# A change to a kernel

A Trainium2 kernel in raw Bass. Each change is traced through the code before it is run; then its result is given, and at the end why.

## The inputs

The reference program's inputs, by name, type and shape:

~~~text
x: float32 [2, 64, 1024]
ctx_4096: float32 [2, 1024, 1024]
L0_xattn_x1_scale: float32 [1]
L0_xattn_x1_zp: float32 [1]
L0_xattn_x2_scale: float32 [1]
L0_xattn_x2_zp: float32 [1]
L0_attn_wq: float32 [1024, 1024]
L0_attn_bq: float32 [1024]
L0_attn_wk: float32 [1024, 256]
L0_attn_bk: float32 [256]
L0_attn_wv: float32 [1024, 256]
L0_attn_bv: float32 [256]
L0_ffn_A: float32 [64, 16, 1024]
L0_ffn_B: float32 [64, 1024, 16]
L0_ffn_Wr: float32 [64, 1024]
L1_xattn_affine_w: float32 [16]
L1_xattn_affine_b: float32 [1]
L1_attn_Wq: float32 [1024, 1024]
L1_attn_Wk: float32 [1024, 256]
L1_attn_Wv: float32 [1024, 256]
L1_attn_Wo: float32 [1024, 1024]
L1_ffn_route_w: float32 [8, 1024]
L1_ffn_A: float32 [8, 16, 1024]
L1_ffn_Bw: float32 [8, 1024, 16]
~~~

## The kernel

This version passes the check below. Parts that the changes do not touch are left out, as marked.

~~~python
from contextlib import ExitStack
import numpy as np
import concourse.bass as bass
from concourse import mybir
F32 = mybir.dt.float32
BF16 = mybir.dt.bfloat16
U32 = mybir.dt.uint32
ALU = mybir.AluOpType
ACT = mybir.ActivationFunctionType
AX = mybir.AxisListType
P = 128
NB = 2
S = 64
D = 1024
KT = D // P
HALF = 512
H, KV, DH = 32, 8, 32
DKV = KV * DH
NPTS = 1024
NN = 16
TILES = NB * NPTS // P
KROWS = 24
FEAT = 56
LO, HI = 128, 8
EXPERTS, RANK = 64, 16
EXP1 = 8
SCALING0 = 2.0
QMAX = 255.0
QMID = 128.0
EPS = 1e-5
ATTN_SCALE = float(1.0 / np.sqrt(np.float32(DH)))
# ... lines 32 to 44 stand in the diff
def shape_constants():
    c = np.zeros((P, C_ALL), np.float32)
    c[:, C_ID:C_ID + P] = np.eye(P, dtype=np.float32)
    half = DH // 2
    inv = (1.0 / np.float32(10000.0) ** (np.arange(half, dtype=np.float32) / np.float32(half))).astype(np.float32)
    pos = (np.arange(P) % S).astype(np.float32)
    ang = (pos[:, None] * inv[None, :]).astype(np.float32)
    c[:, C_COS:C_COS + DH] = np.tile(np.cos(ang), (1, 2))
# ... lines 53 to 62 left out
def build(nc, A, out):
    with ExitStack() as ctx:
        sems = {}
        def sem(name):
            if name not in sems:
                sems[name] = ctx.enter_context(nc.semaphore(name))
            return sems[name]
        def sb(name, shape, dt=F32):
            return ctx.enter_context(nc.sbuf_tensor(name, shape, dt))
# ... lines 72 to 76 left out
        xn = sb("xn", [P, D])
        xnT = sb("xnT", [P, D])
        bufX = sb("bufX", [P, 2048])
        bufY = sb("bufY", [P, 2048])
        bufZ = sb("bufZ", [P, 1280])
        vsb = sb("vsb", [P, NB, DKV])
        hi_bits = sb("hi_bits", [P, 3, TILES * NN], U32)
# ... lines 84 to 86 left out
        cst = sb("cst", [P, C_ALL])
        scal = sb("scal", [P, 24])
        sc2 = sb("sc2", [P, 16])
        stats = sb("stats", [P, 4, 6])
        mv = sb("mv", [P, 2])
        rstd = sb("rstd", [P, 3])
        negm = sb("negm", [P, 1])
        smx = sb("smx", [P, H])
        sden = sb("sden", [P, H])
        v8 = sb("v8", [P, 4, 8])
        idx = sb("idx", [P, TILES, NN], U32)
        lof = sb("lof", [P, TILES * NN])
        loT = sb("loT", [P, len(GROUPS), P], BF16)
# ... lines 100 to 111 stand in the diff
        maskb = cst[:, C_MASK:C_MASK + S]
        lof_bits = lof[:, :].bitcast(U32)
        iota8 = cst[:, C_IOTA:C_IOTA + HI]
        pcol = cst[:, C_PCOL:C_PCOL + 1]
        idle_pat = cst[:, C_ID:C_ID + P].bitcast(BF16)
        s1, z1, s2, z2 = (scal[:, i:i + 1] for i in range(4))
        r1, r2, d1, d2, ss = (sc2[:, i:i + 1] for i in range(5))
        banks = ctx.enter_context(nc.psum_tensor("banks", [P, 4 * NPTS], F32))
# ... lines 120 to 122 left out
        bank = [pair[i // 2][:, (i % 2) * HALF:(i % 2 + 1) * HALF] for i in range(8)]
# ... lines 124 to 129 left out
        Wq1 = ard[:, :].rearrange("p (k n) -> p k n", k=KT)
        W0 = are[:, :].rearrange("p (k n) -> p k n", k=KT)
        Wkv1 = are[:, 8192:12288].rearrange("p (k n) -> p k n", k=KT)
        LOb = [are[:, 0:8192].bitcast(BF16), ring[:, :].bitcast(BF16)]
# ... lines 134 to 143 left out
        bias = bufY[0:1, 0:1536]
        c1T = xnT[:, :].bitcast(BF16).rearrange("p (k b m) -> p k b m", k=KT, b=NB)
        xnTk = xnT[:, :].rearrange("p (k m) -> p k m", k=KT)
        qT = bufZ[:, 0:1024].rearrange("p (c m) -> p c m", c=8)
        kTt = bufZ[:, 1024:1280].rearrange("p (a m) -> p a m", a=2)
        PT = bufX[:, :].rearrange("p (r c m) -> p r c m", r=4, c=4)
        PT_AT = (0, 3, 1, 2)
# ... lines 151 to 161 stand in the diff
        pts = bufX[:, 0:3 * w].rearrange("p (q m) -> p q m", q=3)
        left = bufX[:, 3 * w:6 * w].rearrange("p (q m) -> p q m", q=3)
        ptp = bufX[:, 6 * w:14 * w].bitcast(BF16)[:, 0:15 * w].rearrange("p (t q m) -> p t q m", t=5, q=3)
        feat = bufX[:, D:D + w * FEAT].rearrange("p (m f) -> p m f", m=w)
        FEAT_PAIR = (3, 1)
        w1T = knn_rows[:, 0:KT * (EXP1 + P)].rearrange("p (k n) -> p k n", k=KT)
        def layer_weights(l):
            if l == 0:
                return (lambda k, h: W0[:, k, h * HALF:(h + 1) * HALF], lambda k: W0[:, k, D:D + DKV],
                        lambda k: W0[:, k, D + DKV:D + 2 * DKV])
            return (lambda k, h: Wq1[:, k, h * HALF:(h + 1) * HALF], lambda k: Wkv1[:, k, 0:DKV],
                    lambda k: Wkv1[:, k, DKV:2 * DKV])
# ... lines 174 to 178 left out
        def _(sp):
            def load(dst, src, name):
                sp.dma_start(dst, src).then_inc(sem(name), 16)
# ... lines 182 to 186 left out
            sp.wait_ge(sem("ld_cst"), 16)
# ... lines 188 to 195 left out
            sp.wait_ge(sem("ctx_quant"), 5)
# ... lines 197 to 200 left out
            for i in range(4):
                sp.wait_ge(sem("prep_filled"), 4 * i + 4)
                load(slot[i].rearrange("p (k n) -> p k n", k=16),
                     A["L0_ffn_B"].rearrange("k (p i) r -> p k (i r)", i=8)[:, 16 * i:16 * i + 16, :], f"ld_b{i}")
            sp.wait_ge(sem("qkv_done"), 1)
            load(Wkv1[:, :, 0:DKV], A["L1_attn_Wk"].rearrange("(k p) n -> p k n", p=P), "ld_wk")
            load(Wkv1[:, :, DKV:2 * DKV], A["L1_attn_Wv"].rearrange("(k p) n -> p k n", p=P), "ld_wv")
            sp.wait_ge(sem("stats_ready"), 3)
# ... lines 209 to 211 left out
            def low_rows(i):
                t0, t1 = GROUPS[i]
                b, r = t0 // 8, slice((t0 % 8) * NN, (t0 % 8) * NN + (t1 - t0) * NN)
                sp.wait_ge(sem("loT_ready"), i + 1)
                sp.dma_start(lo_scratch[b, r, :], loT[0:(t1 - t0) * NN, i, :]).then_inc(sem("flat_done"), 16)
                sp.wait_ge(sem("flat_done"), 16 * (i + 1))
                sp.wait_ge(sem("prep_filled"), 24 + 8 * b)
                for q in range(t0 // 2, t1 // 2):
                    c = q % 4
                    load(LOb[b][:, 4096 * c:4096 * c + 4096],
                         lo_scratch[b, 32 * c:32 * c + 32, :].rearrange("p n -> (p n)").partition_broadcast(P), f"row_done{q}")
            low_rows(0)
            sp.wait_ge(sem("h0_filled"), 2)
# ... lines 225 to 231 stand in the diff
                sp.dma_start(out_v[:, h * HALF:(h + 1) * HALF], xout[:, h * HALF:(h + 1) * HALF]).then_inc(sem("stored"), 16)
            sp.wait_ge(sem("stored"), 32)
        @block.tensor
        def _(pe):
            mm, tp = nc.tensor.matmul, nc.tensor.transpose
            def dist(t):
                b, u, n4 = t // 8, (t // 4) % 2, t % 4
# ... lines 239 to 243 left out
                elif t:
                    pe.wait_ge(sem("dist_free"), t - 1 if t in (14, 15) else t)
# ... lines 246 to 248 left out
                m.then_inc(sem("dist_ready"), 1)
            def hold_clock(n, bk, low=0):
                for _ in range(n):
                    mm(bank[bk][low:P, 0:2 * P], idle_pat[:, low:P], idle_pat[:, :], start=True, stop=True)
# ... lines 253 to 256 left out
            def transpose_x(n):
                for h in range(2):
                    pe.wait_ge(sem("xn_ready"), 2 * NORM_OF[n] + h + 1)
# ... lines 260 to 262 left out
            def prep(g, bk):
# ... lines 264 to 268 left out
                for q in range(4):
                    if g < 16:
                        k, c = 2 * j + q // 2, q % 2
                        src = slot[s][:, c * D + k * P:c * D + (k + 1) * P]
                    else:
                        o = (g % 2) * HALF + q * P
                        src = permuted[(g - 16) // 2][:, o:o + P]
# ... lines 276 to 281 left out
            def add_bias(g):
                k0, n = ((0, HALF), (HALF, HALF), (D, DKV), (D + DKV, DKV))[g]
                mm(qkv_out[g], onesr[:, :], bias[:, k0:k0 + n], start=True, stop=False)
            def transpose_low(i):
                t0, t1 = GROUPS[i]
                pe.wait_ge(sem("lo_ready"), i + 1)
# ... lines 288 to 299 stand in the diff
                        m = tp(bank[4 + a][:, c * P:(c + 1) * P], bufX[:, (4 * a + c) * P:(4 * a + c + 1) * P], ident)
                    m.then_inc(sem("qT_filled"), 1)
                def scores(u):
                    a, rp = u // 2, u % 2
                    pe.wait_ge(sem("qkT_ready"), 5 + a)
# ... lines 305 to 318 left out
                def values(u):
                    a, rp = u // 2, u % 2
                    pe.wait_ge(sem("v_ready"), 8)
# ... lines 322 to 333 left out
                def heads_transposed(a):
                    pe.wait_ge(sem("heads_ready"), a + 1)
                    for c in range(4):
                        m = tp(bank[0 if a else 4][:, c * P:(c + 1) * P], xn[:, (4 * a + c) * P:(4 * a + c + 1) * P], ident)
                    m.then_inc(sem("oT_filled"), 1)
                def out_projection(h, cs):
                    for c in cs:
# ... lines 341 to 363 stand in the diff
                values(0)
                values(1)
                scores(2)
                heads_transposed(0)
# ... lines 368 to 381 left out
            def first_attention():
                wq, wk, wv = layer_weights(0)
                def project(g, w, filled, loaded, at=()):
                    pe.wait_ge(sem(loaded), 16)
                    for k in range(KT):
                        if k in at:
                            dist(at[k])
                        m = mm(qkv_out[g], xnTk[:, k, :], w(k), start=False, stop=(k == KT - 1))
                    m.then_inc(sem(filled), 1)
                def queries_transposed(h):
                    pe.wait_ge(sem("rope_done"), 2 + h)
# ... lines 393 to 423 left out
                pe.wait_ge(sem("rope_done"), 1)
                for a in range(2):
                    m = tp(bank[6][:, a * P:(a + 1) * P], bufX[:, D + a * P:D + (a + 1) * P], ident)
                m.then_inc(sem("kT_filled"), 1)
# ... lines 428 to 431 left out
                pe.wait_ge(sem("qkT_ready"), 3)
                for r in range(4):
                    scores(r)
                pe.wait_ge(sem("v_ready"), 4)
# ... lines 436 to 466 left out
            pe.wait_ge(sem("xnT_ready"), 4)
# ... lines 468 to 496 left out
            pe.wait_ge(sem("stats_ready"), 2)
# ... lines 498 to 503 left out
            pe.wait_ge(sem("xnT_ready"), 6)
# ... lines 505 to 507 left out
            pe.wait_ge(sem("xnT_ready"), 8)
# ... lines 509 to 521 left out
            pe.wait_ge(sem("loT_ready"), 1)
# ... lines 523 to 534 left out
            for h in range(2):
                for c in range(KT):
                    if (h, c) in ((0, 1),):
                        dist({(0, 1): 15}[h, c])
                    if (h, c) == (0, 1):
                        transpose_low(1)
# ... lines 541 to 575 stand in the diff
                    for k in range(4):
                        o = (4 * (i % 2) + k) * P
                        m = tp(bk[:, k * P:(k + 1) * P], (a1raw if i < 2 else permuted[8])[:, o:o + P], ident)
                else:
# ... lines 580 to 605 stand in the diff
            pe.wait_ge(sem("f1_evac"), 5)
            pe.wait_ge(sem("xnT_ready"), 12)
            for k in range(KT):
                m = mm(bank[6][:, 0:EXP1 + P], xnTk[:, k, :], w1T[:, k, :], start=(k == 0), stop=(k == KT - 1))
# ... lines 610 to 612 left out
            tp(bank[7][:, 0:P], xn[:, 0:P], ident).then_inc(sem("whT_filled"), 1)
# ... lines 614 to 618 left out
        def _(act):
            cp = nc.scalar.copy
# ... lines 621 to 626 left out
            def permute(u):
                if u < 8:
                    if u % 2 == 0:
                        act.wait_ge(sem(f"ld_b{u // 2}"), 16)
                    src = slot[u // 2][:, 1024 * (u % 2):1024 * (u % 2) + 1024].rearrange("p (k i r) -> p i k r", k=8, i=8)
                else:
                    src = b1raw.rearrange("p k i r -> p i k r")
                cp(permuted[u].rearrange("p (i k r) -> p i k r", i=8, k=8), src).then_inc(sem("perm_ready"), 1)
            def evac_prep(g, bk):
                act.wait_ge(sem("prep_filled"), g + 1)
                s, j = (g // 4) % 4, g % 4
                if g < 16:
                    dst = AT[:, 2 * j:2 * j + 2, 256 * s:256 * s + 256]
                    src = bank[bk][:, :].rearrange("p (k n) -> p k n", k=2)
                else:
                    dst = BT[:, 2 * s + j // 2, (j % 2) * HALF:(j % 2 + 1) * HALF]
                    src = bank[bk][:, :]
                cp(dst, src).then_inc(sem("prep_evac"), 1)
            def first_attention():
                def evac_queries(h):
                    act.wait_ge(sem("qT_filled"), h + 1)
                    cp(bufZ[:, h * HALF:(h + 1) * HALF], bank[2 + h][:, :]).then_inc(sem("qkT_ready"), 1)
                def exponentials(r):
                    act.wait_ge(sem("scores_shifted"), r + 1)
                    p = bufY[:, r * HALF:(r + 1) * HALF]
                    nc.scalar.activation(p, p, ACT.Exp, scale=ATTN_SCALE).then_inc(sem("probs_ready"), 1)
                def evac_probs(r):
                    act.wait_ge(sem("PT_filled"), r + 1)
                    cp(bufX[:, r * HALF:(r + 1) * HALF], bank[2 + r][:, :]).then_inc(sem("PT_ready"), 1)
                act.wait_ge(sem("kT_filled"), 1)
                cp(bufZ[:, D:D + 2 * P], bank[6][:, 0:2 * P]).then_inc(sem("qkT_ready"), 1)
                evac_queries(0)
                act.wait_ge(sem("qkv_done"), 1)
                for b in range(NB):
                    for dup in range(2):
                        cp(vsb[S * dup:S * dup + S, b, :], bank[7][S * b:S * b + S, 0:DKV]).then_inc(sem("v_ready"), 1)
                evac_queries(1)
                act.wait_ge(sem("wrT_filled"), 1)
                cp(wrT[:, :, :].rearrange("p k e -> p (k e)"), bank[6][:, :]).then_inc(sem("wrT_ready"), 1)
# ... lines 666 to 680 left out
            def load(dst, src, name):
                act.dma_start(dst, src).then_inc(sem(name), 16)
# ... lines 683 to 699 left out
            nc.scalar.activation(quant_x, xn[:, :], ACT.Relu, bias=z1, scale=r1).then_inc(sem("x_quant"), 1)
# ... lines 701 to 703 left out
            for h in range(2):
                act.wait_ge(sem("xnT_filled"), h + 1)
                for b in range(NB):
                    src = bank[2 + h][:, :].rearrange("p (k m) -> p k m", k=4)[:, :, S * b:S * b + S]
                    cp(c1T[:, 4 * h:4 * h + 4, b, S * b:S * b + S], src).then_inc(sem("xnT_ready"), 1)
            for i in range(3, 7):
                scale_ctx(i)
            def column_sums(b):
                act.wait_ge(sem("xattn0_filled"), b + 1)
                o, s = S * b, S * (1 - b)
                for h in range(2):
                    nc.scalar.activation(bufX[o:o + S, h * HALF:(h + 1) * HALF], bank[4 + 2 * b + h][s:s + S, :],
                                         ACT.Copy, scale=sc2[s:s + S, 2:3]).then_inc(sem("colsum_ready"), 1)
# ... lines 717 to 722 left out
            def evac_stage(n):
                for h in range(2):
                    act.wait_ge(sem("xnT_filled"), 2 * n + h + 1)
                    cp(xnT[:, h * HALF:(h + 1) * HALF], bank[2 + h][:, :]).then_inc(sem("xnT_ready"), 1)
# ... lines 727 to 731 left out
            def evac_low(i):
                n = (GROUPS[i][1] - GROUPS[i][0]) * NN
                act.wait_ge(sem("loT_filled"), i + 1)
                bk, o = LOW_AT[i]
                nc.scalar.activation(loT[0:n, i, :], bank[bk][0:n, o:o + P], ACT.Copy, bias=-ONE_ULP)\
                    .then_inc(sem("loT_ready"), 1)
            act.wait_ge(sem("route_top"), 1)
            nc.scalar.activation(rt[:, 256:320], rt[:, 0:64], ACT.Exp, bias=rstd[:, 2:3]).then_inc(sem("route_exp"), 1)
# ... lines 740 to 748 left out
            for h in range(2):
                act.wait_ge(sem("hgT_filled"), h + 1)
                cp(xnT[:, h * HALF:(h + 1) * HALF], bank[2 + h][:, :]).then_inc(sem("hgT_ready"), 1)
            act.wait_ge(sem("ld_f1"), 48)
# ... lines 753 to 778 stand in the diff
            def exponentials(u):
                act.wait_ge(sem("scores_shifted"), 4 + u + 1)
                p = bufY[:, u * HALF:(u + 1) * HALF]
                nc.scalar.activation(p, p, ACT.Exp, scale=ATTN_SCALE).then_inc(sem("probs_ready"), 1)
            def evac_probs(u):
                act.wait_ge(sem("PT_filled"), 4 + u + 1)
                cp(bufX[:, PT_AT[u] * HALF:(PT_AT[u] + 1) * HALF].rearrange("p (r m) -> p r m", r=2),
                   half_of(u)).then_inc(sem("PT_ready"), 1)
# ... lines 787 to 799 stand in the diff
            evac_probs(1)
            queries(1)
            evac_heads(0)
            for u in (2, 3):
# ... lines 804 to 809 left out
            cp(xnTk[:, 0, :], bank[7][:, 0:P]).then_inc(sem("whT_ready"), 1)
        @block.vector
        def _(dve):
            v = nc.vector
            chain = [0]
            def link(ins):
                chain[0] += 1
                ins.then_inc(sem("dve_chain"), 1)
                dve.wait_ge(sem("dve_chain"), chain[0])
            def statistics(h, view=None):
                return v.bn_stats(stats[:, h, :], x[:, h * HALF:(h + 1) * HALF] if view is None else view)
            def aggregate(n, parts=2):
                v.bn_aggr(mv[:, :], stats[:, 0:parts, :]).then_inc(sem("stats_ready"), 1)
                dve.wait_ge(sem("stats_ready"), n + 1)
                v.tensor_scalar(negm[:, :], mv[:, 0:1], -1.0, None, ALU.mult).then_inc(sem("mean_ready"), 1)
            def normalise(n, meanwhile=None, parts=2):
                v.bn_aggr(mv[:, :], stats[:, 0:parts, :]).then_inc(sem("stats_ready"), 1)
                if meanwhile:
                    meanwhile()
                dve.wait_ge(sem("rstd_ready"), n + 1)
                for h in range(2):
                    c = slice(h * HALF, (h + 1) * HALF)
                    ins = v.tensor_scalar(xn[:, c], x[:, c], mv[:, 0:1], rstd[:, 0:1], ALU.subtract, ALU.mult)
                    ins.then_inc(sem("xn_ready" if n else "xn_normal"), 1)
                return ins
            def first_max(t):
                dve.wait_ge(sem("dist_ready"), t + 1)
# ... lines 837 to 840 left out
            def take_out(t):
                if t:
                    dve.wait_ge(sem("tile_done"), t)
                v.match_replace(knn_d[:, :], v8[:, 0, :], dist_of(t)[:, :], LOWEST).then_inc(sem("dist_free"), 1)
            def second_max(t):
                dve.wait_ge(sem("dist_free"), t + 1)
                v.max(v8[:, 1, :], knn_d[:, :]).then_inc(sem("max_done"), 1)
            def second_index(t):
                dve.wait_ge(sem("max_done"), 2 * t + 2)
                v.max_index(idx[:, t, 8:16], v8[:, 1, :], knn_d[:, :]).then_inc(sem("tile_done"), 1)
# ... lines 851 to 863 left out
            def index_parts(i):
# ... lines 865 to 867 left out
                dve.wait_ge(sem("tile_done"), t1)
                v.tensor_scalar(lof_bits[:, c], ib, LO - 1, ONE_ULP_BITS, ALU.bitwise_and, ALU.bitwise_or)\
                    .then_inc(sem("lo_ready"), 1)
            def high_bits():
                dve.wait_ge(sem("tile_done"), TILES)
                for s in range(3):
                    v.tensor_scalar(hi_bits[:, s, :], idx[:, :, :].rearrange("p t k -> p (t k)"), LO * HI >> (s + 1), None,
                                    ALU.bitwise_and).then_inc(sem("hi_bits_set"), 1)
            def onehot(q):
                b, c = q // 4, q % 4
# ... lines 878 to 884 stand in the diff
                dst = flat.rearrange("p (j r d) -> p r j d", j=g, d=DH)
                a = prod.rearrange("p (j r d) -> p r j d", j=g, d=DH)
                def table(t, w):
                    return t.unsqueeze(1).unsqueeze(1).to_broadcast([P, nr, g, w])
                v.tensor_tensor(a, ps, table(cosb, DH), ALU.mult)
                v.tensor_tensor(dst[:, :, :, 0:hd], ps[:, :, :, hd:DH], table(sinb[:, 0:hd], hd), ALU.mult)
                link(v.tensor_tensor(dst[:, :, :, hd:DH], ps[:, :, :, 0:hd], table(sinb[:, hd:DH], hd), ALU.mult))
                v.tensor_tensor(flat, flat, prod, ALU.add).then_inc(sem("rope_done"), 1)
            def first_attention():
                dve.wait_ge(sem("k_filled"), 1)
                rope(bank[6][:, 0:DKV], D, 1)
                search(24, 29)
                for h in range(2):
                    dve.wait_ge(sem("q_filled"), h + 1)
# ... lines 899 to 909 left out
                for r in range(4):
                    dve.wait_ge(sem("probs_ready"), r + 1)
                    ins = v.tensor_reduce(sdv[:, r], bufY[:, r * HALF:(r + 1) * HALF].rearrange("p (a j m) -> p a j m", a=2, j=4),
# ... lines 913 to 916 left out
                for n in range(2):
# ... lines 918 to 920 left out
                    for u in range(2):
                        b = bank[(2 if n else 6) + u].rearrange("p (a n g d) -> p n a g d", a=2, n=2, g=4)[:, n]
                        for a in range(2):
                            ins = v.tensor_tensor(ov[:, a, :, u, :], b[:, a], rd[:, a, :, u].unsqueeze(2).to_broadcast([P, 4, DH]),
                                                  ALU.mult)
                    link(ins)
                    xs, xh = (t[:, :].rearrange("p (a n m) -> p n a m", a=2, n=2)[:, n] for t in (x, xn))
                    link(v.tensor_tensor(xs, xs, xh, ALU.add))
                    for a in range(2):
                        ins = v.bn_stats(stats[:, 2 * n + a, :], xs[:, a])
                link(ins)
            def features():
# ... lines 933 to 939 left out
                v.tensor_tensor(ptp[:, 2], left[:, :, :], ptp[:, 1], ALU.subtract).then_inc(sem("parts_ready"), 1)
# ... lines 941 to 946 left out
            def quantiser():
                dve.wait_ge(sem("scal_spread"), 1)
                link(v.tensor_copy(scal[:, 0:4], bank[4][:, 0:4]))
                v.reciprocal(sc2[:, 0:1], s1).then_inc(sem("scal_ready"), 1)
                v.reciprocal(sc2[:, 1:2], s2).then_inc(sem("scal_ready"), 1)
                v.tensor_scalar(sc2[:, 2:3], z1, -1.0, QMID, ALU.mult, ALU.add).then_inc(sem("scal_ready"), 1)
                v.tensor_scalar(sc2[:, 3:4], z2, -1.0, QMID, ALU.mult, ALU.add).then_inc(sem("scal_ready"), 1)
                v.tensor_tensor(sc2[:, 4:5], s1, s2, ALU.mult).then_inc(sem("scal_ready"), 1)
# ... lines 955 to 965 left out
            def sums():
                dve.wait_ge(sem("totals_filled"), 1)
                v.scalar_tensor_tensor(out=sc2[:, 6:7], in0=d1, scalar=float(D), in1=bank[2][:, 0:1],
                                       op0=ALU.mult, op1=ALU.add).then_inc(sem("totals_read"), 1)
# ... lines 970 to 977 left out
            for b in range(NB):
                dve.wait_ge(sem("xattn0_filled"), b + 1)
                o = S * b
                for h in range(2):
                    dve.wait_ge(sem("colsum_ready"), 2 * b + h + 1)
                    ins = v.scalar_tensor_tensor(out=bufX[o:o + S, D + h * HALF:D + (h + 1) * HALF],
                                                 in0=bank[4 + 2 * b + h][o:o + S, :], scalar=sc2[o:o + S, 7:8],
                                                 in1=bufX[o:o + S, h * HALF:(h + 1) * HALF], op0=ALU.add, op1=ALU.add)
                    if b:
                        link(ins)
                        xs = x[:, h * HALF:(h + 1) * HALF]
                        link(v.scalar_tensor_tensor(out=xs, in0=bufX[:, D + h * HALF:D + (h + 1) * HALF], scalar=ss,
                                                    in1=xs, op0=ALU.mult, op1=ALU.add))
                        ins = statistics(h)
                if b == 0:
                    ins.then_inc(sem("sum0_free"), 1)
# ... lines 994 to 999 left out
            v.tensor_scalar(wsel[:, 16:24], cst[:, C_SELJ:C_SELJ + 8], sc2[:, 8:9], None, ALU.mult)\
                .then_inc(sem("wsel_ready"), 1)
# ... lines 1002 to 1011 left out
            v.tensor_scalar(rstd[:, 2:3], v8[:, 2, 0:1], -1.0, None, ALU.mult).then_inc(sem("route_top"), 1)
# ... lines 1013 to 1022 left out
            for h in range(2):
                dve.wait_ge(sem("h0_filled"), h + 1)
                if h == 0:
                    dve.wait_ge(sem("xnT_ready"), 8)
# ... lines 1027 to 1037 left out
            for h in range(2):
                if h:
                    search(72, 75)
                    second_max(TILES - 1)
                    second_index(TILES - 1)
                    index_parts(3)
                dve.wait_ge(sem("ffn0_filled"), h + 1)
                xv = x[:, h * HALF:(h + 1) * HALF]
                ins = v.scalar_tensor_tensor(out=xv, in0=bank[6 + h][:, :], scalar=sc2[:, 11:12], in1=xv, op0=ALU.mult, op1=ALU.add)
# ... lines 1047 to 1091 stand in the diff
                pd = bufY[:, u * HALF:(u + 1) * HALF].rearrange("p (c m) -> p c m", c=8)
                mx = rt[:, 8 * u:8 * u + 8]
                link(v.tensor_tensor(pd.rearrange("p (r j) m -> p r j m", r=2), half_of(u).rearrange("p r (j m) -> p r j m", j=4),
                                     maskb.unsqueeze(1).unsqueeze(1).to_broadcast([P, 2, 4, S]), ALU.add))
# ... lines 1096 to 1098 left out
            def divide(a):
                for u in (2 * a, 2 * a + 1):
                    dve.wait_ge(sem("probs_ready"), 4 + u + 1)
                    ins = v.tensor_reduce(sden[:, 8 * u:8 * u + 8], bufY[:, u * HALF:(u + 1) * HALF].rearrange("p (c m) -> p c m", c=8),
                                          AX.X, ALU.add)
                link(ins)
                link(v.reciprocal(smx[:, 16 * a:16 * a + 16], sden[:, 16 * a:16 * a + 16]))
                dve.wait_ge(sem("attn_filled"), 3 + a)
                v.tensor_tensor(xn[:, a * HALF:(a + 1) * HALF].rearrange("p (s u d) -> p u s d", s=8, u=2),
# ... lines 1108 to 1120 stand in the diff
            divide(1)
            for h in range(2):
                dve.wait_ge(sem("wo_filled"), h + 1)
                xs = x[:, h * HALF:(h + 1) * HALF]
                link(v.tensor_tensor(xs, bank[4 + h][:, :], xs, ALU.add))
                ins = statistics(h)
# ... lines 1127 to 1135 left out
            dve.wait_ge(sem("xnT_ready"), 12)
            v.tensor_tensor(xn[:, 0:P].rearrange("p (e r) -> p e r", r=RANK),
                            bank[6][:, EXP1:EXP1 + P].rearrange("p (e r) -> p e r", r=RANK),
                            rt[:, 16:24].unsqueeze(2).to_broadcast([P, EXP1, RANK]), ALU.mult).then_inc(sem("wh_ready"), 1)
# ... lines 1140 to 1145 left out
        def _(pool):
# ... lines 1147 to 1150 left out
            g.memset(rstd[:, 1:2], -0.5).then_inc(sem("ones_set"), 1)
            g.memset(c1T[:, :, :, :].rearrange("p k b m -> p (k b m)"), 1.0).then_inc(sem("c1T_ones"), 1)
            def power(n):
                pool.wait_ge(sem("stats_ready"), n + 1)
                g.tensor_scalar(veps[:, :], mv[:, 1:2], EPS, None, ALU.add).then_inc(sem("veps_ready"), 1)
                pool.wait_ge(sem("veps_ready"), n + 1)
                g.tensor_tensor(rstd[:, 0:1], veps[:, :], rstd[:, 1:2], ALU.pow).then_inc(sem("rstd_ready"), 1)
                if n in (1, 2):
                    pool.wait_ge(sem("rstd_ready"), n + 1)
                    pool.wait_ge(sem("mean_ready"), n)
                    for h in range(2):
                        c = slice(h * HALF, (h + 1) * HALF)
                        g.tensor_scalar(xn[:, c], x[:, c], negm[:, :], rstd[:, 0:1], ALU.add, ALU.mult).then_inc(sem("xn_ready"), 1)
# ... lines 1164 to 1166 left out
            power(0)
            for i, (b, k, n) in enumerate(CHUNKS):
                if i == 1:
                    pool.wait_ge(sem("x_quant"), 1)
                    g.tensor_scalar(xn[:, :], quant_x, 1.0, -QMID, ALU.mult, ALU.add).then_inc(sem("xn_ready"), 2)
# ... lines 1172 to 1179 stand in the diff
        "L1_attn_Wq", "L1_attn_Wk", "L1_attn_Wv", "L1_attn_Wo", "L1_ffn_route_w", "L1_ffn_A", "L1_ffn_Bw"]
def kernel(**inputs):
    import concourse.bacc as bacc
    from concourse.bass_utils import run_bass_kernel_spmd
# ... lines 1184 to 1193 left out
~~~

## The check

Each version is built for the chip and then run in the instruction-level simulator with its race detector on. The run must end, and the outputs must be finite and agree with the reference within bounds. A version can fail by a data race, a semaphore race, a deadlock, NaN or inf, wrong values, a read of memory that it has not written, or a refusal by the build. The simulator fills memory that was never written with NaN and refuses most reads of bytes that still belong to an earlier tile.

## Change 1, to the kernel above

~~~diff
--- before.py
+++ after.py
@@ -32,13 +32,15 @@
 LOWEST = -3.0e38
 U8 = mybir.dt.uint8
 PAIRS = TILES // 2
+GATHERED = (0, 1, 4, 5, 2, 3, 6, 7)
 PICKS = ((0, 2), (2, 4), (4, 6), (6, 7), (7, 8))
+EVEN_PICKS = 3
 GROUPS = ((0, 8), (8, 12), (12, 14), (14, 16))
-LOW_AT = ((7, 0), (2, 0), (3, 0), (2, 256))
+LOW_AT = ((7, 0), (2, 0), (3, 0), (6, 256))
 MASKED = -1.0e30
 ONE_ULP = 8388608.0
 ONE_ULP_BITS = 0x4B000000
-NORM_OF = (0, 1, 2, 4, 5)
+NORM_OF = (0, 1, 2, 3, 4)
 CHUNKS = tuple((i // 4, 2 * (i % 4), 2) for i in range(7)) + ((1, 6, 1), (1, 7, 1))
 C_ID, C_COS, C_SIN, C_MASK, C_IOTA, C_PCOL, C_SELJ, C_SELK = 0, 128, 160, 192, 256, 264, 265, 273
 C_ALL = 289
@@ -100,12 +102,16 @@
         rt = sb("rt", [P, 6 * EXPERTS])
         tbl = bufZ[:, 0:192].rearrange("p (t c) -> p t c", t=3)
         tpart = sb("tpart", [P, 3, 64], BF16)
-        wsel = sb("wsel", [P, 24])
+        wsel = sb("wsel", [P, 32])
+        meanT = sb("meanT", [P, P])
+        turn = sb("turn", [P, 2 * DH])
+        shift3 = sb("shift3", [P, 1])
         veps = sb("veps", [P, 1])
         bperm = sb("bperm", [P, 2 * HALF])
         onesr = bufY[0:1, 1536:1536 + P]
         scale_row = bufY[0:1, 1536 + P:1540 + P]
         xout = bufX[:, 0:D]
+        wsum = bufY[:, 0:3 * HALF]
         ident = cst[:, C_ID:C_ID + P]
         cosb = cst[:, C_COS:C_COS + DH]
         sinb = cst[:, C_SIN:C_SIN + DH]
@@ -151,11 +157,16 @@
         def half_of(u):
             return pair[u % 2][:, :].rearrange("p (r m) -> p r m", r=2)[:, :, 256 * (u // 2):256 * (u // 2) + 256]
         BT1 = knn_d[:, :]
-        def gathered(p0, p1, r):
-            m = 2 * NN * (p1 - p0)
-            o = NPTS * ((p0 + 2) % 4)
+        def gathered(s0, s1, r):
+            m = 2 * NN * (s1 - s0)
+            o = NPTS * ((s0 + 2) % 4)
             return banks[:, o:o + m * 32].rearrange("p (m h r) -> p m h r", m=m, r=r)
         permuted = [(are if u < 4 else ring)[:, 1024 * (u % 4):1024 * (u % 4) + 1024] for u in range(8)] + [bperm[:, :]]
+        def neighbours_of(s0, s1):
+            p0 = GATHERED[s0]
+            n4 = 2 * (p0 % 2)
+            t = xnT[:, :].rearrange("p (j u b n k) -> p u b n k j", j=4, u=2, b=NB, n=4)
+            return t[:, (p0 // 2) % 2, p0 // 4, n4:n4 + 2 * (s1 - s0), :, :].rearrange("p n k j -> p (n k) j")
         knn_L, knn_R = ([knn_rows[32 * b:32 * b + KROWS, HALF * i:HALF * (i + 1)].bitcast(BF16) for b in range(NB)]
                         for i in range(2))
         w = NB * NPTS // P
@@ -225,7 +236,7 @@
             load(Wq1, A["L1_attn_Wq"].rearrange("(k p) n -> p k n", p=P), "ld_wq")
             for i in range(1, len(GROUPS)):
                 low_rows(i)
-            sp.wait_ge(sem("picked"), 4)
+            sp.wait_ge(sem("xT_added"), 3)
             load(Wo, A["L1_attn_Wo"].rearrange("(k p) n -> p k n", p=P), "ld_wo")
             for h in range(2):
                 sp.wait_ge(sem("out_ready"), h + 1)
@@ -288,12 +299,16 @@
                 bk, o = LOW_AT[i]
                 tp(bank[bk][0:(t1 - t0) * NN, o:o + P], lof[:, t0 * NN:t1 * NN], ident).then_inc(sem("loT_filled"), 1)
             def second_attention():
-                wq, wk, wv = layer_weights(1)
-                def project(o, w, ks, filled):
+                wq = layer_weights(1)[0]
+                sides = {"kv": (bank[7], lambda k: Wkv1[:, k, :], 0), "q0": (bank[4], lambda k: wq(k, 0), HALF),
+                         "q1": (bank[5], lambda k: wq(k, 1), 2 * HALF)}
+                def project(side, ks):
+                    o, w, _ = sides[side]
                     for k in ks:
-                        m = mm(o, xnTk[:, k, :], w(k), start=(k == 0), stop=(k == KT - 1))
-                    if ks[-1] == KT - 1:
-                        m.then_inc(sem(filled), 1)
+                        mm(o[:, :], xnTk[:, k, :], w(k), start=(k == 0), stop=False)
+                def take_mean(side, filled):
+                    o, _, c = sides[side]
+                    mm(o[:, :], meanT[:, :], wsum[:, c:c + HALF], start=False, stop=True).then_inc(sem(filled), 1)
                 def queries_transposed(a):
                     pe.wait_ge(sem("rope_done"), 5 + a)
                     for c in range(4):
@@ -341,23 +356,42 @@
                         m = mm(bank[4 + h][:, :], xnTk[:, c, :], Wo[:, c, h * HALF:(h + 1) * HALF], start=(c == 0), stop=(c == KT - 1))
                     if cs[-1] == KT - 1:
                         m.then_inc(sem("wo_filled"), 1)
-                every = range(KT)
+                evens, odds = range(0, KT, 2), range(1, KT, 2)
                 pe.wait_ge(sem("ld_wk"), 32)
-                project(bank[6][:, 0:DKV], wk, every, "k_filled")
+                pe.wait_ge(sem("ld_wv"), 32)
+                pe.wait_ge(sem("xT_added"), EVEN_PICKS)
+                project("kv", evens)
+                pe.wait_ge(sem("xT_added"), len(PICKS))
+                for h in range(2):
+                    for k in range(4 * h, 4 * h + 4):
+                        m = tp(bank[h][:, (k % 4) * P:(k % 4 + 1) * P], xnTk[:, k, :], ident)
+                    m.then_inc(sem("mixed_filled"), 1)
+                project("kv", odds)
                 pe.wait_ge(sem("ld_wq"), 32)
-                project(bank[4], lambda k: wq(k, 0), every, "q_filled")
-                pe.wait_ge(sem("ld_wv"), 32)
-                project(bank[7][:, 0:DKV], wv, every, "qkv_done")
+                pe.wait_ge(sem("stats_ready"), 5)
+                tp_mean = mv[:, 0:1].to_broadcast([P, P])
+                mm(bank[6][:, 256:256 + P], tp_mean, ident, start=True, stop=True).then_inc(sem("mean_filled"), 1)
+                project("q0", (0, 2))
+                pe.wait_ge(sem("wsum_ready"), 1)
+                pe.wait_ge(sem("meanT_ready"), 1)
+                take_mean("kv", "k_filled")
+                project("q0", (4, 6, 1, 3, 5, 7))
+                pe.wait_ge(sem("wsum_ready"), 2)
+                take_mean("q0", "q_filled")
+                project("q1", (0, 2))
                 pe.wait_ge(sem("rope_done"), 4)
                 for a in range(2):
-                    m = tp(bank[6][:, 256 + a * P:256 + (a + 1) * P], bufX[:, D + a * P:D + (a + 1) * P], ident)
+                    m = tp(bank[6][:, a * P:(a + 1) * P], bufX[:, D + a * P:D + (a + 1) * P], ident)
                 m.then_inc(sem("kT_filled"), 1)
+                project("q1", (4, 6))
                 queries_transposed(0)
-                project(bank[5], lambda k: wq(k, 1), range(0, 4), "q_filled")
+                project("q1", (1, 3))
+                pe.wait_ge(sem("x_kept"), 2)
                 pe.wait_ge(sem("qkT_ready"), 4)
                 scores(0)
                 scores(1)
-                project(bank[5], lambda k: wq(k, 1), range(4, KT), "q_filled")
+                project("q1", (5, 7))
+                take_mean("q1", "q_filled")
                 probs_transposed(0)
                 probs_transposed(1)
                 queries_transposed(1)
@@ -541,35 +575,8 @@
                     m = mm(expert_out(h, 6), xnTk[:, c, :], BT[:, c, :].rearrange("p (i q) -> p i q", i=8)[:, :, 64 * h:64 * h + 64],
                            start=(c == 0), stop=(c == KT - 1))
                 m.then_inc(sem("ffn0_filled"), 1)
-            transpose_low(2)
-            pe.wait_ge(sem("xn_ready"), 8)
-            pe.wait_ge(sem("wsel_ready"), 1)
-            for hi in range(HI):
-                m = mm(bank[6][:, 8 * hi:8 * hi + 8], xn[:, hi * LO:(hi + 1) * LO], wsel[:, 16:24], start=True, stop=True)
-            m.then_inc(sem("table_filled"), 1)
-            pe.wait_ge(sem("loT_ready"), 2)
-            transpose_low(3)
-            pe.wait_ge(sem("table_ready"), 1)
-            for p in range(PAIRS):
-                b = p // 4
-                if p == 0:
-                    pe.wait_ge(sem("dist_free"), TILES)
-                if p == 3:
-                    pe.wait_ge(sem("loT_ready"), 4)
-                if p == 4:
-                    pe.wait_ge(sem("picked"), 1)
-                if p == 6:
-                    pe.wait_ge(sem("picked"), 2)
-                pe.wait_ge(sem("onehot_ready"), p + 1)
-                for g in (2 * p, 2 * p + 1):
-                    for kk in range(NN):
-                        blk = (g % 8) * NN + kk
-                        for part in range(3):
-                            m = mm(bank[(g + 4) % 8][:, kk * 32:(kk + 1) * 32], LOb[b][:, blk * P:(blk + 1) * P],
-                                   tpart[:, part, 32 * b:32 * b + 32], start=(part == 0), stop=(part == 2))
-                m.then_inc(sem("gather_filled"), 1)
             def f1_transposes(i):
-                bk = bank[6 + i % 2]
+                bk = bank[i % 2]
                 if i > 1:
                     pe.wait_ge(sem("f1_evac"), i - 1)
                 if i < 4:
@@ -580,26 +587,47 @@
                     for k in range(KT):
                         m = tp(bk[:, k * EXP1:(k + 1) * EXP1], rwraw[:, k * P:(k + 1) * P], ident[0:EXP1, 0:EXP1])
                 m.then_inc(sem("f1_filled"), 1)
+            transpose_low(2)
             pe.wait_ge(sem("ld_f1"), 48)
+            pe.wait_ge(sem("dist_free"), TILES - 1)
+            f1_transposes(0)
+            f1_transposes(1)
+            transpose_low(3)
             pe.wait_ge(sem("perm_ready"), 9)
-            R = bufY[:, 0:D].rearrange("p (u m j) -> p u j m", u=2, j=4)
-            for u in range(2):
-                pe.wait_ge(sem("picked"), len(PICKS) if u else 3)
-                if u == 0:
-                    f1_transposes(0)
-                    f1_transposes(1)
-                for j in range(4):
-                    m = tp(bank[4 + j // 2][:, (j % 2) * 256 + u * P:(j % 2) * 256 + (u + 1) * P], R[:, u, j, :], ident)
-                    if u and j % 2:
-                        m.then_inc(sem("mixed_filled"), 1)
-                if u == 0:
-                    f1_transposes(2)
-                    f1_transposes(3)
-                else:
-                    f1_transposes(4)
-                    hold_clock(30, 7)
+            f1_transposes(2)
+            f1_transposes(3)
+            f1_transposes(4)
+            pe.wait_ge(sem("loT_ready"), 3)
             transpose_x(3)
-            pe.wait_ge(sem("xnT_ready"), 10)
+            pe.wait_ge(sem("wsel_scaled"), 1)
+            for hi in range(HI):
+                m = mm(bank[6][:, 0:64].rearrange("p (b h j) -> p h b j", b=NB, h=HI)[:, hi], xn[:, hi * LO:(hi + 1) * LO],
+                       wsel[:, 24:32].rearrange("p (b j) -> p b j", b=NB), start=True, stop=True)
+            m.then_inc(sem("table_filled"), 1)
+            pe.wait_ge(sem("table_ready"), 1)
+            for s in range(PAIRS):
+                p = GATHERED[s]
+                b = p // 4
+                if s == 0:
+                    pe.wait_ge(sem("dist_free"), TILES)
+                if s == 1:
+                    pe.wait_ge(sem("loT_ready"), 4)
+                if s == 2:
+                    pe.wait_ge(sem("f1_evac"), 5)
+                if s == 3:
+                    pe.wait_ge(sem("xnT_ready"), 10)
+                if s == 4:
+                    pe.wait_ge(sem("xT_added"), 1)
+                if s == 6:
+                    pe.wait_ge(sem("xT_added"), 2)
+                pe.wait_ge(sem("onehot_ready"), s + 1)
+                for g in (2 * p, 2 * p + 1):
+                    for kk in range(NN):
+                        blk = (g % 8) * NN + kk
+                        for part in range(3):
+                            m = mm(bank[(2 * s + g % 2 + 4) % 8][:, kk * 32:(kk + 1) * 32], LOb[b][:, blk * P:(blk + 1) * P],
+                                   tpart[:, part, 32 * b:32 * b + 32], start=(part == 0), stop=(part == 2))
+                m.then_inc(sem("gather_filled"), 1)
             second_attention()
             hold_clock(26, 2)
             transpose_x(4)
@@ -753,26 +781,25 @@
             permute(8)
             evac_low(1)
             evac_low(2)
+            act.wait_ge(sem("dist_ready"), TILES)
+            for h in range(2):
+                act.wait_ge(sem("f1_filled"), h + 1)
+                cp(w1T[:, 4 * h:4 * h + 4, EXP1:EXP1 + P], bank[h][:, :].rearrange("p (k n) -> p k n", k=4))\
+                    .then_inc(sem("f1_evac"), 1)
             evac_low(3)
-            R = bufY[:, 0:D].rearrange("p (u b n k j) -> p u b n k j", u=2, b=NB, n=4, k=NN)
-            for i, (p0, p1) in enumerate(PICKS):
-                n4 = 2 * (p0 % 2)
-                act.wait_ge(sem("chosen"), i + 1)
-                cp(R[:, (p0 // 2) % 2, p0 // 4, n4:n4 + 2 * (p1 - p0), :, :].rearrange("p n k j -> p (n k) j"),
-                   gathered(p0, p1, 4)[:, :, 0, :]).then_inc(sem("picked"), 1)
-                if i == 2:
-                    act.wait_ge(sem("dist_ready"), TILES)
-                    for h in range(2):
-                        act.wait_ge(sem("f1_filled"), h + 1)
-                        cp(w1T[:, 4 * h:4 * h + 4, EXP1:EXP1 + P], bank[6 + h][:, :].rearrange("p (k n) -> p k n", k=4))\
-                            .then_inc(sem("f1_evac"), 1)
-                    act.wait_ge(sem("tile_done"), TILES)
-                    for h in range(2):
-                        act.wait_ge(sem("f1_filled"), h + 3)
-                        cp(BT1[:, h * HALF:(h + 1) * HALF], bank[6 + h][:, :]).then_inc(sem("f1_evac"), 1)
+            act.wait_ge(sem("tile_done"), TILES)
+            for h in range(2):
+                act.wait_ge(sem("f1_filled"), h + 3)
+                cp(BT1[:, h * HALF:(h + 1) * HALF], bank[h][:, :]).then_inc(sem("f1_evac"), 1)
             act.wait_ge(sem("f1_filled"), 5)
-            cp(w1T[:, :, 0:EXP1], bank[6][:, 0:KT * EXP1].rearrange("p (k n) -> p k n", k=KT)).then_inc(sem("f1_evac"), 1)
+            cp(w1T[:, :, 0:EXP1], bank[0][:, 0:KT * EXP1].rearrange("p (k n) -> p k n", k=KT)).then_inc(sem("f1_evac"), 1)
             evac_stage(3)
+            for h in range(2):
+                act.wait_ge(sem("mixed_filled"), h + 1)
+                nc.scalar.activation(x[:, h * HALF:(h + 1) * HALF], bank[h][:, :], ACT.Identity, bias=shift3[:, :])\
+                    .then_inc(sem("x_kept"), 1)
+            act.wait_ge(sem("mean_filled"), 1)
+            nc.scalar.activation(meanT[:, :], bank[6][:, 256:256 + P], ACT.Copy, scale=-1.0).then_inc(sem("meanT_ready"), 1)
             def queries(a):
                 act.wait_ge(sem("qT_filled"), 3 + a)
                 cp(bufZ[:, a * HALF:(a + 1) * HALF], bank[4 + a][:, :]).then_inc(sem("qkT_ready"), 1)
@@ -787,13 +814,15 @@
             def evac_heads(a):
                 act.wait_ge(sem("oT_filled"), a + 1)
                 cp(xnT[:, a * HALF:(a + 1) * HALF], bank[0 if a else 4][:, :]).then_inc(sem("oT_ready"), 1)
-            act.wait_ge(sem("kT_filled"), 2)
-            cp(bufZ[:, D:D + 2 * P], bank[6][:, 256:512]).then_inc(sem("qkT_ready"), 1)
-            queries(0)
-            act.wait_ge(sem("qkv_done"), 2)
+            act.wait_ge(sem("rstd_ready"), 5)
+            act.wait_ge(sem("k_filled"), 2)
             for b in range(NB):
                 for dup in range(2):
-                    cp(vsb[S * dup:S * dup + S, b, :], bank[7][S * b:S * b + S, 0:DKV]).then_inc(sem("v_ready"), 1)
+                    nc.scalar.activation(vsb[S * dup:S * dup + S, b, :], bank[7][S * b:S * b + S, DKV:2 * DKV], ACT.Copy,
+                                         scale=rstd[S * b:S * b + S, 0:1]).then_inc(sem("v_ready"), 1)
+            act.wait_ge(sem("kT_filled"), 2)
+            cp(bufZ[:, D:D + 2 * P], bank[6][:, 0:256]).then_inc(sem("qkT_ready"), 1)
+            queries(0)
             exponentials(0)
             exponentials(1)
             evac_probs(0)
@@ -878,7 +907,7 @@
                 dve.wait_ge(sem(f"row_done{q}"), 16)
                 a = LOb[b][:, 4096 * c:4096 * c + 4096]
                 v.tensor_scalar(a, a, pcol, None, ALU.is_equal).then_inc(sem("onehot_ready"), 1)
-            def rope(src, lo, g):
+            def rope(src, lo, g, cosb=cosb, sinb=sinb):
                 hd, nr = DH // 2, src.shape[1] // (g * DH)
                 ps = src.rearrange("p (r j d) -> p r j d", j=g, d=DH)
                 flat, prod = bufX[:, lo:lo + nr * g * DH], bufZ[:, lo:lo + nr * g * DH]
@@ -1047,45 +1076,49 @@
                 link(ins)
                 ins = statistics(h)
             link(ins)
-            normalise(3, lambda: onehot(0))
+            v.bn_aggr(mv[:, :], stats[:, 0:2, :]).then_inc(sem("stats_ready"), 1)
+            dve.wait_ge(sem("stats_ready"), 4)
+            for h in range(2):
+                c = slice(h * HALF, (h + 1) * HALF)
+                v.tensor_scalar(xn[:, c], x[:, c], mv[:, 0:1], None, ALU.subtract).then_inc(sem("xn_ready"), 1)
+            v.tensor_tensor(shift3[:, :], mv[:, 0:1], scal[:, 20:21], ALU.add).then_inc(sem("shift_ready"), 1)
+            dve.wait_ge(sem("rstd_ready"), 4)
+            dve.wait_ge(sem("wsel_ready"), 1)
+            v.tensor_scalar(wsel[:, 24:32], wsel[:, 16:24], rstd[:, 0:1], None, ALU.mult).then_inc(sem("wsel_scaled"), 1)
             high_bits()
+            onehot(GATHERED[0])
             dve.wait_ge(sem("table_filled"), 1)
-            link(v.tensor_copy(tbl[:, 0, :].rearrange("p (b h j) -> p h b j", b=NB, h=HI),
-                               bank[6][:, 0:64].rearrange("p (h b j) -> p h b j", h=HI, b=NB)))
-            link(v.tensor_copy(tpart[:, 0, :], tbl[:, 0, :]))
-            link(v.tensor_tensor(tbl[:, 1, :], tbl[:, 0, :], tpart[:, 0, :], ALU.subtract))
+            tps = bank[6][:, 0:64]
+            link(v.tensor_copy(tpart[:, 0, :], tps))
+            link(v.tensor_tensor(tbl[:, 1, :], tps, tpart[:, 0, :], ALU.subtract))
             link(v.tensor_copy(tpart[:, 1, :], tbl[:, 1, :]))
-            link(v.tensor_tensor(tbl[:, 2, :], tbl[:, 1, :], tpart[:, 1, :], ALU.subtract))
-            v.tensor_copy(tpart[:, 2, :], tbl[:, 2, :]).then_inc(sem("table_ready"), 1)
-            def pick(p0, p1):
-                m = 2 * NN * (p1 - p0)
-                dve.wait_ge(sem("gather_filled"), p1)
+            v.tensor_tensor(tpart[:, 2, :], tbl[:, 1, :], tpart[:, 1, :], ALU.subtract).then_inc(sem("table_ready"), 1)
+            def pick(s0, s1):
+                m, c = 2 * NN * (s1 - s0), 2 * NN * GATHERED[s0]
+                dve.wait_ge(sem("gather_filled"), s1)
                 for s in range(3):
-                    got = gathered(p0, p1, 16 >> s)
-                    ins = v.copy_predicated(got[:, :, 0, :], hi_bits[:, s, 2 * NN * p0:2 * NN * p1].unsqueeze(2)
+                    got = gathered(s0, s1, 16 >> s)
+                    ins = v.copy_predicated(got[:, :, 0, :], hi_bits[:, s, c:c + m].unsqueeze(2)
                                             .to_broadcast([P, m, 16 >> s]), got[:, :, 1, :])
-                    if s < 2:
-                        link(ins)
-                ins.then_inc(sem("chosen"), 1)
+                    link(ins)
+                dve.wait_ge(sem("xnT_ready"), 10)
+                to = neighbours_of(s0, s1)
+                v.tensor_tensor(to, gathered(s0, s1, 4)[:, :, 0, :], to, ALU.add).then_inc(sem("xT_added"), 1)
             dve.wait_ge(sem("hi_bits_set"), 3)
-            onehot(1)
-            onehot(2)
-            onehot(3)
-            onehot(4)
-            onehot(5)
-            for i, (p0, p1) in enumerate(PICKS):
-                pick(p0, p1)
+            for q0 in range(1, 6):
+                onehot(GATHERED[q0])
+            for i, (q0, q1) in enumerate(PICKS):
+                pick(q0, q1)
                 if i == 0:
-                    onehot(6)
-                    onehot(7)
+                    onehot(GATHERED[6])
+                    onehot(GATHERED[7])
             for h in range(2):
                 dve.wait_ge(sem("mixed_filled"), h + 1)
-                xs = x[:, h * HALF:(h + 1) * HALF]
-                ins = v.scalar_tensor_tensor(out=xs, in0=bank[4 + h][:, :], scalar=scal[:, 20:21], in1=xs, op0=ALU.add, op1=ALU.add)
-                link(ins)
-                ins = statistics(h)
+                ins = statistics(h, bank[h][:, :])
             link(ins)
-            normalise(4)
+            v.bn_aggr(mv[:, :], stats[:, 0:2, :]).then_inc(sem("stats_ready"), 1)
+            dve.wait_ge(sem("rstd_ready"), 5)
+            link(v.tensor_scalar(turn[:, :], cst[:, C_COS:C_COS + 2 * DH], rstd[:, 0:1], None, ALU.mult))
             rden = smx[:, :].rearrange("p (a s u) -> p a u s", a=2, u=2)
             def shift(u):
                 dve.wait_ge(sem("scores_filled"), 4 + u + 1)
@@ -1108,13 +1141,13 @@
                                 pair[3][:, :].rearrange("p (u a s d) -> p u a s d", u=2, a=2, s=8)[:, :, a],
                                 rden[:, a].unsqueeze(3).to_broadcast([P, 2, 8, DH]), ALU.mult).then_inc(sem("heads_ready"), 1)
             dve.wait_ge(sem("k_filled"), 2)
-            rope(bank[6][:, 0:DKV], D, 1)
+            rope(bank[7][:, 0:DKV], D, 1, turn[:, 0:DH], turn[:, DH:2 * DH])
             dve.wait_ge(sem("q_filled"), 3)
-            rope(bank[4], 0, 4)
+            rope(bank[4], 0, 4, turn[:, 0:DH], turn[:, DH:2 * DH])
             shift(0)
             shift(1)
             dve.wait_ge(sem("q_filled"), 4)
-            rope(bank[5], HALF, 4)
+            rope(bank[5], HALF, 4, turn[:, 0:DH], turn[:, DH:2 * DH])
             divide(0)
             shift(2)
             shift(3)
@@ -1172,8 +1205,26 @@
                 pool.wait_ge(sem("ctx_quant"), i + 1)
                 g.tensor_scalar(c2[:, b, k:k + n, :].rearrange("p k n -> p (k n)"), quant[:, i % 2, 0:n * D], 1.0,
                                 -QMID, ALU.mult, ALU.add).then_inc(sem("c2_ready"), 1)
-            for n in range(1, 6):
-                power(n)
+            chain = [0]
+            def column_totals(w, o):
+                n = w.shape[2]
+                for k in range(1, KT):
+                    if k > 1:
+                        pool.wait_ge(sem("pool_chain"), chain[0])
+                    if k < KT - 1:
+                        chain[0] += 1
+                    g.tensor_tensor(wsum[:, o:o + n], w[:, 0, :] if k == 1 else wsum[:, o:o + n], w[:, k, :], ALU.add)                        .then_inc(sem("pool_chain" if k < KT - 1 else "wsum_ready"), 1)
+            power(1)
+            power(2)
+            pool.wait_ge(sem("ld_wk"), 32)
+            pool.wait_ge(sem("ld_wv"), 32)
+            column_totals(Wkv1, 0)
+            power(3)
+            pool.wait_ge(sem("ld_wq"), 32)
+            pool.wait_ge(sem("f1_filled"), 5)
+            column_totals(Wq1, HALF)
+            power(4)
+            power(5)
 _INS = ["x", "ctx_4096", "L0_xattn_x1_scale", "L0_xattn_x1_zp", "L0_xattn_x2_scale", "L0_xattn_x2_zp",
         "L0_attn_wq", "L0_attn_bq", "L0_attn_wk", "L0_attn_bk", "L0_attn_wv", "L0_attn_bv",
         "L0_ffn_A", "L0_ffn_B", "L0_ffn_Wr", "L1_xattn_affine_w", "L1_xattn_affine_b",
~~~

### Trace

**1. Hunks in order.**
- Constants: `GATHERED`, `EVEN_PICKS`; `LOW_AT[3]` moves to bank 6, `NORM_OF` changes.
- Buffers: `wsel` grows to 32, `meanT`, `turn`, `shift3` are new, `wsum` is bufY 0:1536. `gathered` goes by slot, and `neighbours_of` views xnT.
- SP: `Wo` waits `xT_added` 3.
- PE: second-layer projections gain `take_mean`. The f1 transposes move to banks 0/1, the table matmul takes raw `xn`, and gathers follow `GATHERED`.
- ACT: f1 evacuation moves, `x` is rebuilt from banks 0/1, `meanT` is new, and v is scaled from bank 7.
- DVE: norms 3 and 4 are unfolded, picks add into xnT, rope uses `turn`.
- Pool: `column_totals` is added between powers.

**2. Is the algebra the same?** DVE writes xn = x - mean3. The table contracts over tokens with `wsel[:, 24:32]` = wsel·rstd3, so the table equals the old one. xnT becomes (x - mean3 + nb)ᵀ. Transposed back with `shift3` = mean3 + scal[20], it gives x + nb + scal[20], the old `x`. Norm 4 ignores a per-row constant, so statistics on banks 0/1 serve. `tp_mean` gives lhsT[k,m] = mean[k]; against ident, out[m,n] = mean[n], and meanT = -mean[n]. `take_mean` then adds -mean[m]·Σ_p wsum[p,n], and wsum sums over k. rstd4 enters q and k through `turn`, and v through `scale=rstd[...]`. Columns 128:192 of cst are cos then sin, as `turn` splits them.

**3. Slots and banks.** PE writes bank (2s + g%2 + 4)%8: s=0 gives 4,5; s=1 gives 6,7; s=2 gives 0,1; s=3 gives 2,3; s=4 gives 4,5; s=7 gives 2,3. `gathered` starts at 1024·((s0+2)%4): s0=0 is bank 4, s0=2 bank 0, s0=4 bank 4, s0=6 bank 0, s0=7 bank 2. They agree. Reuse at s=4 waits `xT_added` 1 (s 0,1 picked), and s=6 waits 2 (s 2,3). s=2 waits `f1_evac` 5 and s=3 waits `xnT_ready` 10.

**4. neighbours_of.** xnT column = 256j + 128u + 64b + 16n + k. s0=0: p0=0, u=0, b=0, n 0:4, 64 entries. s0=2: p0=4, u=0, b=1. s0=4: p0=2, u=1, b=0. s0=6: p=6, n 0:2, 32 entries. s0=7: n 2:4. Mask columns start at 32·GATHERED[s0], the right tiles. Even chunks (u=0) are complete after two picks, and `EVEN_PICKS` = 3 also frees bank 7. Odd chunks wait five. Each add follows `link(ins)` and `xnT_ready` 10.

**5. Can Wo overwrite live one-hots?** LOb[0] serves p 0..3, that is s 0,1,4,5. `xT_added` 3 means s 0..5 are gathered. If Wo lies in are 0:8192 this is enough; the old `picked` 4 left p=7 reading ring, so Wo cannot have been there. Its view line is left out.

**6. Bank 6 and `LOW_AT[3]`.** Does `transpose_low(3)` hit DVE's read of ffn0 half 0? `lo_ready` 4 comes from `index_parts(3)`, on DVE after the h=0 read and its link. Can the table matmul write bank 6 while ACT reads columns 256:384? `f1_transposes(4)` waits `f1_evac` 3, which ACT raises after `evac_low(3)` on its FIFO. Slot 1 also waits `loT_ready` 4, and the table's reads end by `table_ready`. Bank 3 holds low 2, and `transpose_x(3)` waits `loT_ready` 3.

**7. f1 transposes in banks 0/1.** The guard is `dist_free` 15, so tile 15 must not lie there. `dist_of` is left out; tiles 14 and 15 are double-buffered by the `t - 1` wait, and slot 0 (banks 4,5) waits for `TILES`, which fits tile 15 there. Nothing printed contradicts it.

**8. Semaphore counts.** `xn_ready`: 2, 4, 6, then 8 from norm 3, then 10 from norm 5; `NORM_OF` (…,3,4) asks 7,8 and 9,10. `stats_ready` 5 is index 4. `k_filled` 2, `q_filled` 3 and 4, `kT_filled` 2, `v_ready` 8, `qkT_ready` 4..6 and `rope_done` 4..6 all match. `onehot_ready` s+1 follows the same permutation. Nothing printed waits for `picked`, `chosen` or `qkv_done` 2 any longer.

**9. Deadlock.** Pool: kv totals need ld_wk/ld_wv, power(3) needs stats 4, q totals need ld_wq and `f1_filled` 5, power(4) needs stats 5. PE reaches `f1_filled` 5 before it needs anything of rstd4. DVE's norm 3 needs power(3), which precedes the f1 wait. ACT's `rstd_ready` 5 follows `meanT`, and PE's kv mean needs only `wsum_ready` 1 and `meanT_ready`. No cycle appears.

**10. wsum in bufY.** The Pool chain: k=1 incs to 1, k=2 waits 1, …, k=7 waits 6 and raises `wsum_ready`. The next writers are `shift(0)` on 0:512 after `k_filled`, `shift(1)` on 512:1024 after `q_filled` 3, and `shift(2)` on 1024:1536 after `q_filled` 4; each follows the matching `take_mean`. Does a raw f1 buffer lie in 0:512 while Pool writes? The old R used 0:1024 before a1raw and rwraw were transposed, so those two are elsewhere. b1raw's place is left out, and permute(8) is not ordered with the kv totals, so a risk stays.

**11. mv, rstd, x, shift3.** PE reads mv after stats 5; the next bn_aggr is behind wo_filled. rstd's rewrite by power(4) follows DVE's wsel scaling by `stats_ready` 5. ACT writes x after `mixed_filled`, which follows DVE's read of x and its shift3 write through `xT_added`. DVE's next read of x is after `wo_filled`, and PE had waited `x_kept` 2 by then. That wait also keeps scores off banks 0/1.

**12. Two engines reading one bank.** ACT's x copy and DVE's `statistics(h, bank[h])` both start at `mixed_filled` h+1. Rope and the v copies both read bank 7 at `k_filled` 2. The Trainium skill's PSUM page says even two reads of one bank and quadrant at once collide on silicon. No bytes are changed, so a race detector that looks for a write stays silent; whether this one models read pairs is not shown. This is the main doubt.

**13. Legality and space.** The DVE adds take one PSUM operand each. The table output has a stepped free pattern within one bank, and the broadcast stationary has step 0 in the free dim. Growth is about 0.8 KiB; the total cannot be formed.

**14. Weighing.** No fault is certain. The forecast is a pass. The riskiest new access is the shared read of banks 0/1, followed by scores, closed against writes, for ACT's read, by `pe.wait_ge(sem("x_kept"), 2)`. If that reasoning fails, the failure would be a race from read pairs or from b1raw's place.

Verdict before the run: it passes the check (chance of passing: 64 in 100).

### Result

The version failed with a data race.

~~~text
PsumBankConflict: PSUM bank conflict (core 0): Activation READ(banks) and the earlier DVE READ(banks) both use PSUM bank 0, partitions 0-31, and nothing orders them: the earlier instruction is DVE instruction #221 and engine Activation is only synchronized with DVE instructions through #220.
Prior Instruction I-2655 : DVE BNStats wait:S[mixed_filled]>=1 out=[dt.float32@stats_set:[[24, 128], [1, 6]]] in=[dt.float32@banks_set:[[4096, 128], [1, 512]]] 
Current Instruction I-2181 : ACT Activation wait:S[mixed_filled]>=1 out=[dt.float32@x_set:[[1024, 128], [1, 512]]] in=[dt.float32@banks_set:[[4096, 128], [1, 512]], dt.float32@shift3_set:[[1, 128], [1, 1]], 1, 0] func=ActivationFunctionType.Identity  update:S[x_kept]++1
~~~

## Trying a fix

Step 12 found this: `BNStats` (DVE #221) and ACT's activation into `x` both read bank 0 after `mixed_filled` 1, with ACT ordered only through #220. Bank 1, and bank 7 under `rope` and the v copies, repeat it. ACT must wait for DVE's reads.

~~~diff
--- before.py
+++ after.py
@@ -795,4 +795,5 @@
             cp(w1T[:, :, 0:EXP1], bank[0][:, 0:KT * EXP1].rearrange("p (k n) -> p k n", k=KT)).then_inc(sem("f1_evac"), 1)
             evac_stage(3)
+            act.wait_ge(sem("stats_ready"), 5)
             for h in range(2):
                 act.wait_ge(sem("mixed_filled"), h + 1)
@@ -817,4 +818,5 @@
             act.wait_ge(sem("rstd_ready"), 5)
             act.wait_ge(sem("k_filled"), 2)
+            act.wait_ge(sem("rope_done"), 4)
             for b in range(NB):
                 for dup in range(2):
~~~

`stats_ready` 5 comes from the `bn_aggr` behind both `statistics` reads, and `rope_done` 4 from the add behind the linked reads of bank 7. Neither needs the ACT work that it now holds back, so no cycle appears. No count changes, because only waits are added. `x_kept` and `v_ready` still guard PE's reuse of the banks. The remaining risk is a later fault that this report hid, in code whose lines are partly left out. Chance of passing: 84 in 100.

The patched version passed the check.

The run confirms that the patched version passes in the simulator; it was not run on a chip. It cures the fault by ordering ACT's reads behind DVE's. The bank 7 wait was not tested alone. ACT's copy of half 0 now also waits for DVE's statistics of half 1 and the `bn_aggr`, more than that half needs. The overlaps of ACT and DVE on banks 0, 1 and 7 are given up.

## Why change 1 failed

The Trainium skill's PSUM page gives the rule: ScalarE and VectorE need an order on one bank and quadrant, even for two reads. Before the change, DVE alone read the mixed halves, in banks 4 and 5, and rope took k from bank 6 while ACT took v from bank 7.

On a chip, harm comes wherever the two reads overlap in time: the page measures this pairing raising `PSUM_COLLISION`, status 1004, with mostly wrong data in the colliding reads.

The trace in hindsight. Step 12 found both pairs and cited the rule, but discounted them because "a race detector that looks for a write stays silent", while saying that it was not shown whether this one models read pairs. The run shows that it does. Two waits on one PE count give their two readers no order. Step 14 then wrote "No fault is certain" and leaned on `x_kept` 2, which holds back PE's later scores and does nothing between ACT and DVE.

Step 12's bank 7 pair is likely a second fault of the same kind: both readers wait for `k_filled` 2 and `rstd_ready` 5, and in the printed code neither waits for the other. No run reported it, and the patched version orders it. Step 10's b1raw worry is not borne out: the patched version leaves `permute(8)` and the kv totals as they were and passed. The deciding steps that hold are 9, on the absence of a cycle, and 12, on the pairs themselves.

To carry over. When a change lets two engines access one PSUM bank and quadrant, look for an order between the two accesses, direct or through other engines. Waits of both on the same PE semaphore do not give one, and two unordered reads by ScalarE and VectorE conflict as well.
